# A change to a kernel

A Trainium2 kernel in raw Bass. Each change is traced through the code before it is run; then its result is given, and at the end why.

## The inputs

From the reference program:

~~~python
kernel_name = 'mk_cond_seq_d2_seqx_r4_7f09a1'
~~~

The reference program's inputs, by name, type and shape:

~~~text
x: float32 [4, 512, 256]
cond_2048: float32 [4, 512]
mask_BxS_ff1: float32 [4, 512]
L0_cond_pos: float32 [512, 1, 32]
L0_cond_rms_w: float32 [256]
L0_cond_w_cond: float32 [512, 512]
L0_cond_w_qkv: float32 [256, 768]
L0_cond_w_out: float32 [256, 256]
L1_cond_norm_w: float32 [256]
L1_cond_norm_b: float32 [256]
L1_cond_q_w: float32 [256, 256]
L1_cond_q_b: float32 [256]
L1_cond_k_w: float32 [256, 256]
L1_cond_k_b: float32 [256]
L1_cond_v_w: float32 [256, 256]
L1_cond_v_b: float32 [256]
L1_cond_emb_w: float32 [512, 512]
L1_cond_emb_b: float32 [512]
L1_cond_sb_norm_w: float32 [256]
L1_cond_sb_norm_b: float32 [256]
L1_cond_out_w: float32 [256, 256]
L1_cond_out_b: float32 [256]
~~~

## The kernel

This version passes the check below. Parts that the changes do not touch are left out, as marked.

~~~python
from contextlib import ExitStack
import concourse.bass as bass
from concourse import mybir
F32 = mybir.dt.float32
F16 = mybir.dt.float16
BF16 = mybir.dt.bfloat16
ALU = mybir.AluOpType
ACT = mybir.ActivationFunctionType
AX = mybir.AxisListType
P = 128
B, S, C, H = 4, 512, 256, 16
DH = C // H
HALF = DH // 2
TPB = S // P
NT = B * TPB
CT = C // P
COND = 2 * C
KC = COND // P
G = 4
NG = H // G
KT = TPB
W = DH + 1
W32 = 32
ROWS = 2 * 2 * DH
LAYERS = 2
GROUPS = LAYERS * B * NG
UNIT = 64.0
MASK_VALUE = 1e6
LOWEST = -3e38
NA, ND = 4, 3
SLOTS = 4
SHIFTS = 3
VALUES = 3
KEY_TILE = (("score", 1), ("score", 2), ("shift", 1), ("shift", 2), ("max", 1), ("pieces", None), ("output", None),
            ("max", 3), ("score", 0), ("score", 3), ("shift", 0), ("shift", 3), ("max", 0), ("maxima", None),
            ("values", None), ("max", 2))
RMS_W, NORM_W, NORM_B, Q_B, K_B, SBN_W, SBN_B, EMB_B, MASK = 0, 2, 4, 6, 8, 10, 12, 14, 18
VECS = MASK + NT
LAST = B - 1
def spread(pieces):
    table = {}
    for step, by_tile in pieces.items():
        for k, names in enumerate(by_tile):
            table[step, k] = names
    return table
def turn(kind, b):
    return ("turn", kind, b, 0), ("turn", kind, b, 1)
def qk(layer, b, *chunks):
    return tuple(("qk", layer, b, i) for i in chunks)
def v(layer, b):
    return ("v", layer, b, 0), ("v", layer, b, 1)
def y(layer, b):
    return ("y", layer, b, 0), ("y", layer, b, 1)
def maxima(n, j, *heads):
    return tuple(("max", n, j, h) for h in heads)
def some(*names):
    return tuple(("piece", name) for name in names)
def one(pair):
    return ((pair[0],), (pair[1],))
PIECES = {
# ... lines 61 to 63 left out
    3: ((("embed", 2),), (), (("embed", 3),), ()),
    4: (v(0, 3)[:1], (), (), ()),
}
for _b in range(B):
    _s = 5 + NG * _b
    _other = v(0, 3)[1:] if _b == 0 else v(1, _b - 1)[1:]
    PIECES[_s] = (turn("f0", _b), (), *one(y(0, _b)))
    PIECES[_s + 1] = (_other, (), (), ())
    PIECES[_s + 2] = (turn("p1", _b), qk(1, _b, 0), qk(1, _b, 1), qk(1, _b, 2))
    PIECES[_s + 3] = (qk(1, _b, 3), (), v(1, _b)[:1], ())
PIECES[20] = (qk(1, LAST, 3), (), v(1, LAST)[:1], v(1, LAST)[1:])
PIECES[22] = (*one(turn("f1", 0)), (), ())
PIECES[23] = ((), (), y(1, 0)[:1], ())
PIECES[24] = ((), (), (), y(1, 0)[1:])
PIECES[26] = (*one(turn("f1", 1)), (), ())
PIECES[27] = ((), (), y(1, 1)[:1], ())
PIECES[28] = ((), (), (), y(1, 1)[1:])
PIECES[30] = (*one(turn("f1", 2)), (), ())
PIECES[31] = ((), *one(y(1, 2)), ())
STATISTICS = {}
for _b in range(B):
    STATISTICS[5 + NG * _b, 3] = ("p1", _b, 0)
    STATISTICS[6 + NG * _b, 0] = ("p1", _b, 1)
for _b in range(B - 1):
    STATISTICS[20 + NG * _b, 3] = ("f1", _b, None)
PAIRS = TPB // 2
EARLY = (NG - 1) * G * DH
FIRST_BUSY = 14
LAST_BUSY = (14, 7)
LAST_HALVED = [(0, 1), (0, 0), (1, 0), (1, 1)]
PIECES = spread(PIECES)
OPENING = (
# ... lines 96 to 107 left out
ROW_SCORES = {(0, 0): ((1, 3),), (0, 1): ((2, 0), (2, 1)), (0, 2): ((2, 2),), (0, 3): ((2, 3),)}
for _s in range(1, GROUPS - 2):
    ROW_SCORES.update({(_s, k): ((_s + 2, k),) for k in range(KT)})
TURNED = 1
POOL_SHIFTS = list(range(22, GROUPS))
PARTS_AT = {-1: ((1, 0), (1, 1)), 0: ((1, 2), (1, 3)), 2: ((2, 0), (2, 1)), 3: ((2, 2), (2, 3)),
            5: ((3, 0), (3, 1)), 6: ((3, 2), (3, 3))}
for _b in range(B):
    PARTS_AT[8 + NG * _b] = ((B + _b, 0), (B + _b, 1))
    PARTS_AT[9 + NG * _b] = ((B + _b, 2), (B + _b, 3))
HIGH_BEHIND = [("qk", 0, 0, 2), ("turn", "p0", 1, 0), ("turn", "p0", 1, 1), ("v", 0, 0, 1)]
OUT_AT = {25: 0, 29: 1, 32: 2}
USES = [("p0", 0), ("p0", 1), ("p0", 2), ("p0", 3), ("f0", 0), ("p1", 0), ("f0", 1), ("p1", 1), ("f0", 2), ("p1", 2),
        ("f0", 3), ("p1", 3), ("f1", 0), ("f1", 1), ("f1", 2), ("f1", 3)]
NORMAL = [u for u in USES if u[0] != "f0"]
def exists(group):
    return 0 <= group < GROUPS
def row_scores(s, k):
    return ROW_SCORES.get((s, k), ())
def key_tile(s, k):
    for op, h in KEY_TILE:
# ... lines 129 to 132 left out
                yield op, n, j, h
        if op == "pieces":
            if (s, k) in STATISTICS:
                yield ("statistics",) + STATISTICS[s, k]
            for piece in PIECES.get((s, k), ()):
                yield "piece", piece
        if op == "output" and k == 2 and s:
            yield op, s - 1
        if op == "maxima" and k == TURNED and exists(s + 1):
            yield op, s + 1
        if op == "values" and (s or k):
            yield (op, s, k - 1) if k else (op, s - 1, KT - 1)
def order():
    yield from OPENING
    for s in range(GROUPS):
        for k in range(KT):
            yield from key_tile(s, k)
# ... lines 150 to 163 left out
A, D = places()
SCORED = [h for op, h in KEY_TILE if op == "shift"]
MAXED = [h for op, h in KEY_TILE if op == "max"]
def scored(s, k):
    return A["score", s, k, SCORED[-1]] + 1
def maxed(s):
    return D["max", s, KT - 1, MAXED[-1]] + 1
def turned(use):
    return (D if use[0] == "f1" else A)[("turn",) + use + (CT - 1,)] + 1
def await_turned(engine, q, use):
    engine.wait_ge(q.d_made if use[0] == "f1" else q.a_made, turned(use))
def await_read(engine, q, use):
    kind, b = USES[use]
    layer = int(kind[1])
    if kind[0] == "p":
        engine.wait_ge(q.a_made, max(A["v", layer, b, 1], A["qk", layer, b, 3]) + 1)
    else:
        engine.wait_ge(q.d_made, D["y", layer, b, 1] + 1)
def await_shift(engine, q, n):
    if n in POOL_SHIFTS:
        engine.wait_ge(q.pool_shift, POOL_SHIFTS.index(n) + 1)
    else:
        engine.wait_ge(q.shift_made, dve_shifts(n))
def dve_shifts(n):
    return n + 1 - len([i for i in POOL_SHIFTS if i <= n])
def pair(p):
    return range(2 * p, 2 * p + 2)
def columns(p):
    return slice(2 * p * P, (2 * p + 2) * P)
def last_normal(m):
    return m.XN[(len(NORMAL) - 1) % 2]
def sum_bank(m, t):
    return m.d_banks[t] if t < ND else m.ACC
def last_tokens(m):
    return m.xT[(len(USES) - 1) % 2]
# ... lines 199 to 202 left out
def build(nc, x, condT, mask, tables, vecs, w_cond, w_qkv, w_out, w_qkv1, v_b, emb_w, out_w, out_b, out):
# ... lines 204 to 207 left out
    with ExitStack() as ctx:
        def sb(name, shape, dt=F32):
            return ctx.enter_context(nc.sbuf_tensor(name, shape, dt))
        bank = [ctx.enter_context(nc.psum_tensor(f"bank{i}", [P, 512], F32))[:, :] for i in range(8)]
        m.a_banks, m.d_banks, m.ACC = bank[0:NA], bank[NA:NA + ND], bank[NA + ND]
        m.X = sb("X", [P, NT, C])
        m.O = [sb(f"O{i}", [P, TPB, C]) for i in range(2)]
        m.XN = [sb(f"XN{i}", [P, TPB, C]) for i in range(2)]
        m.xT = [sb(f"xT{i}", [P, CT, 512]) for i in range(2)]
        m.q_s = [sb(f"q_s{i}", [P, 2, 512], F16) for i in range(SLOTS)]
        m.k_s = [sb(f"k_s{i}", [P, 2, 512], F16) for i in range(SLOTS)]
        m.v_aug = [sb(f"v_aug{i}", [P, KT, H, W]) for i in range(VALUES)]
        m.probs = [sb(f"probs{i}", [P, G, 512]) for i in range(KT)]
        m.oT = sb("oT", [P, 512])
        m.kx = sb("kx", [P, B, 512], F16)
        m.kx0 = sb("kx0", [P, P], F16)
        m.idle = sb("idle", [P, 512], F16)
        m.shift = [sb(f"shift{i}", [P, 2, 512], F16) for i in range(SHIFTS)]
        m.row_max = [sb(f"row_max{i}", [P, 2, 2, KT]) for i in range(2)]
# ... lines 227 to 230 left out
        m.inv_sum = sb("inv_sum", [P, KT, G, 1])
# ... lines 232 to 257 left out
        m.rstd = {kind: sb(f"rstd_{kind}", [P, NT]) for kind in ("p0", "p1", "f1")}
        m.tables = sb("tables", [P, 4, 512])
        m.cos, m.sin = [m.tables[:, i, :] for i in range(2)], [m.tables[:, 2 + i, :] for i in range(2)]
        m.halved, m.tanh = [m.tables[:, i, :] for i in range(2)], [m.tables[:, 2 + i, :] for i in range(2)]
        m.plain = [[sb(f"plain{u}{i}", [P, 2, 512]) for i in range(2)] for u in range(2)]
        m.roped = [[sb(f"roped{e}{i}", [P, 512]) for i in range(2)] for e in range(2)]
        m.parts = sb("parts", [P, 2, 4, 512], F16)
        m.v_tmp = sb("v_tmp", [P, TPB, C])
        m.v_bias = sb("v_bias", [P, C])
        m.q_dram = nc.dram_tensor("q_parts", [LAYERS * B, H, 2, 2, DH, S], F16, kind="Internal").ap()
        m.k_dram = nc.dram_tensor("k_parts", [LAYERS * B, H, 2, 2, DH, S], F16, kind="Internal").ap()
        def sem(name):
            return ctx.enter_context(nc.semaphore(name))
        q.a_made = sem("a_made")
        q.a_done = sem("a_done")
        q.d_made = sem("d_made")
        q.d_done = sem("d_done")
        q.values_done = sem("values_done")
        q.acc_copied = sem("acc_copied")
        q.shift_high = sem("shift_high")
        q.shift_made = sem("shift_made")
        q.pool_shift = sem("pool_shift")
        q.pool_high = sem("pool_high")
        q.inv_made = sem("inv_made")
        q.xn_made = sem("xn_made")
        q.xn0_made = sem("xn0_made")
        q.part_pool = sem("part_pool")
        q.part_dve = sem("part_dve")
# ... lines 286 to 305 left out
        q.ident_made = sem("ident_made")
# ... lines 307 to 340 left out
        def _(pe):
            tensor(nc, pe, m, q)
        @block.scalar
        def _(act):
            scalar(act, m, q)
        @block.vector
        def _(dve):
            vector(dve, m, q)
        @block.gpsimd
        def _(pool):
            gpsimd(pool, m, q)
        @block.sync
        def _(sp):
            sync(sp, m, q)
def a_bank(m, place):
    return m.a_banks[place % NA]
def d_bank(m, place):
    return m.d_banks[place % ND]
def chunk_out(pu):
    return 64 * (pu + 1)
def half(h):
    i, a = divmod(h, 2)
    return i, slice(ROWS * a, ROWS * (a + 1))
def tensor(nc, pe, m, q):
    def a_free(place):
        if place >= NA:
            pe.wait_ge(q.a_done, place - NA + 1)
        return a_bank(m, place)
    def d_free(place):
        if place >= ND:
            pe.wait_ge(q.d_done, place - ND + 1)
        return d_bank(m, place)
    def score(s, k, h):
        slot, keys = s % SLOTS, slice(k * P, (k + 1) * P)
        i, rows = half(h)
        bank = a_free(A["score", s, k, h])
        nc.tensor.matmul(bank, m.k_s[slot][rows, i, keys], m.q_s[slot][rows, i, :], start=True, stop=False)
    def shift(s, k, h):
        layer, b = s // (B * NG), s // NG % B
        i, rows = half(h)
        if k == 0 and h == SCORED[0]:
            pe.wait_ge(q.shift_in[s % SHIFTS], 32 * (s // SHIFTS + 1))
            pe.wait_ge(q.units_made, 6)
            if layer and b == 0:
                pe.wait_ge(q.mask_rows, 64)
        keys = m.kx[rows, b, k * P:(k + 1) * P] if layer else m.kx0[rows, :]
        nc.tensor.matmul(a_bank(m, A["score", s, k, h]), keys, m.shift[s % SHIFTS][rows, i, :],
                         start=False, stop=True).then_inc(q.a_made, 1)
    def row_score(n, k, h):
        slot, queries = n % SLOTS, slice(k * P, (k + 1) * P)
        i, rows = half(h)
        if k == 0 and h == MAXED[0]:
            pe.wait_ge(q.operands_in[slot], 32 * (n // SLOTS + 1))
        bank = d_free(D["max", n, k, h])
        nc.tensor.matmul(bank, m.q_s[slot][rows, i, queries], m.k_s[slot][rows, i, :],
                         start=True, stop=True).then_inc(q.d_made, 1)
    def values(s, k):
        pu, g = divmod(s, NG)
        if k == 0:
# ... lines 400 to 404 left out
            if g == 0 and pu < B:
                pe.wait_ge(q.a_done, A["v", 0, pu, 1] + 1)
            elif g == 0:
                pe.wait_ge(q.v_made, KT * (pu - B + 1))
        pe.wait_ge(q.a_done, scored(s, k))
        for h in range(G):
            last = nc.tensor.matmul(m.ACC[W32 * h:W32 * h + W, :], m.v_aug[pu % VALUES][:, k, G * g + h, :],
# ... lines 412 to 414 left out
    def turn_shift(n):
        bank = a_free(A["shift", n]).bitcast(F16)
        await_shift(pe, q, n)
        nc.tensor.transpose(bank[0:G * 2 * KT, 0:P], m.neg_max[n % 2][:, :, :, :, :].rearrange("p a l i q -> p (a l i q)"),
                            m.ident16[:, :]).then_inc(q.a_made, 1)
    def turn_output(s):
        bank = d_free(D["output", s])
        pe.wait_ge(q.acc_copied, s + 1)
        for t in range(KT):
            last = nc.tensor.transpose(bank[:, t * P:(t + 1) * P], m.oT[:, t * P:(t + 1) * P], m.ident[:, :])
        last.then_inc(q.d_made, 1)
    def turn_tokens(piece):
        _, kind, b, h = piece
        bank = d_free(D[piece]) if kind == "f1" else a_free(A[piece])
        if kind == "f0":
            pe.wait_ge(q.d_done, D["output", NG * b + NG - 1] + 1)
            src = m.O[b % 2]
        else:
            n = NORMAL.index((kind, b))
            src = m.XN[n % 2]
            if h == 0 and n == 0:
                pe.wait_ge(q.ident_made, 4)
                pe.wait_ge(q.xn0_made, TPB)
            elif h == 0 and n == len(NORMAL) - 1:
                pe.wait_ge(q.xn0_made, 2 * TPB)
            elif h == 0:
                pe.wait_ge(q.xn_made, TPB * n)
        for t in range(TPB):
            last = nc.tensor.transpose(bank[:, t * P:(t + 1) * P], src[:, t, h * P:(h + 1) * P], m.ident[:, :])
        last.then_inc(q.d_made if kind == "f1" else q.a_made, 1)
    def queries_keys(piece):
        _, layer, b, i = piece
        use = USES.index((("p0", "p1")[layer], b))
        bank = a_free(A[piece])
        if i == 0:
            pe.wait_ge((q.w0_in, q.w1_in)[layer], 16)
            pe.wait_ge(q.a_done, turned(USES[use]))
        for k in range(CT):
            last = nc.tensor.matmul(bank, m.wqkv[layer][:, k, i * P:(i + 1) * P], m.xT[use % 2][:, k, :],
                                    start=(k == 0), stop=(k == CT - 1))
        last.then_inc(q.a_made, 1)
    def token_values(piece):
        _, layer, b, j = piece
        use = USES.index((("p0", "p1")[layer], b))
        bank = a_free(A[piece])
        for t in range(2):
            at = slice((2 * j + t) * P, (2 * j + t + 1) * P)
            for k in range(CT):
                last = nc.tensor.matmul(bank[:, t * C:(t + 1) * C], m.xT[use % 2][:, k, at],
                                        m.wqkv[layer][:, k, 2 * C:3 * C], start=(k == 0), stop=(k == CT - 1))
        last.then_inc(q.a_made, 1)
    def tokens_out(piece):
        _, layer, b, j = piece
        use = USES.index((("f0", "f1")[layer], b))
        bank = d_free(D[piece])
        if j == 0:
            pe.wait_ge(q.late_in, 64)
            if layer:
                pe.wait_ge(q.silu_made, CT * (b + 1))
            else:
                pe.wait_ge(q.a_done, turned(USES[use]))
        for t in range(2):
            at = slice((2 * j + t) * P, (2 * j + t + 1) * P)
            for k in range(CT):
                last = nc.tensor.matmul(bank[:, t * C:(t + 1) * C], m.xT[use % 2][:, k, at], m.wo[layer][:, k, :],
                                        start=(k == 0), stop=(k == CT - 1))
        last.then_inc(q.d_made, 1)
    def conditioning(piece, vector, chunks):
        bank = d_free(D[piece])
        for c in chunks:
            for k in range(KC):
                last = nc.tensor.matmul(bank[:, c * B:(c + 1) * B], m.wc[:, k, c * P:(c + 1) * P], vector[:, k, :],
                                        start=(k == 0), stop=(k == KC - 1))
        last.then_inc(q.d_made, 1)
    def keep_busy(count, bank):
        for _ in range(count):
            nc.tensor.matmul(bank, m.idle[:, 0:P], m.idle[:, :], start=True, stop=True)
    def last_batch():
        values(GROUPS - 1, KT - 1)
        pe.wait_ge(q.d_done, len(D))
        for p in range(PAIRS):
            pe.wait_ge(q.last_copied, p + 1)
# ... lines 497 to 553 left out
def scalar(act, m, q):
    def made(place):
        act.wait_ge(q.a_made, place + 1)
        return a_bank(m, place)
    def exponential(s, k, h):
        bank = made(A["score", s, k, h])
        if s and h == SCORED[0]:
            act.wait_ge(q.values_done, KT * (s - 1) + k + 1)
        act.activation(m.probs[k][:, h, :], bank, ACT.Exp, scale=1.0 if s >= B * NG else float(DH) ** -0.5)\
            .then_inc(q.a_done, 1)
    def copy_output(s):
        act.wait_ge(q.values_done, KT * (s + 1))
        if s:
            act.wait_ge(q.d_made, D["output", s - 1] + 1)
        act.activation(m.oT[:, :], m.ACC, ACT.Copy).then_inc(q.acc_copied, 1)
    def copy_shift(n):
        bank = made(A["shift", n]).bitcast(F16)
        if n >= 2:
            act.wait_ge(q.shift_in[(n - 2) % SHIFTS], 32 * ((n - 2) // SHIFTS + 1))
        act.activation(m.shift_rows[n % 2][:, :], bank[0:G * 2 * KT, 0:P], ACT.Copy).then_inc(q.a_done, 1)
    def tokens(piece):
        _, kind, b, h = piece
        use = USES.index((kind, b))
        if use >= 2 and kind != "f1":
            await_read(act, q, use - 2)
        to = m.xT[use % 2][:, h, :]
        if kind == "f1":
            act.wait_ge(q.d_done, D[piece] + 1)
            if b:
                act.wait_ge(q.silu_made, CT * (b - 1) + h + 1)
            act.activation(m.tanh[h], m.halved[h], ACT.Tanh).then_inc(q.tanh_made, 1)
            return
        bank = made(A[piece])
        if kind == "p0":
            act.wait_ge(q.d_done, D["modulate",] + 1)
            act.wait_ge(q.mod_made, CT)
            act.activation(to, bank, ACT.Identity, bias=m.mod0_shift[:, h, b:b + 1], scale=m.mod0_scale[:, h, b:b + 1])\
                .then_inc(q.a_done, 1)
        if kind == "f0":
            act.activation(to, bank, ACT.Copy).then_inc(q.a_done, 1)
        if kind == "p1":
            act.activation(to, bank, ACT.Identity, bias=m.vecs[:, NORM_B + h:NORM_B + h + 1],
                           scale=m.vecs[:, NORM_W + h:NORM_W + h + 1]).then_inc(q.a_done, 1)
    def queries_keys(piece):
        _, layer, b, i = piece
        pu, side = B * layer + b, i // 2
        bank = made(A[piece])
# ... lines 601 to 604 left out
        if layer:
            at = (K_B if side else Q_B) + i % 2
            act.activation(m.plain[pu % 2][side][:, i % 2, :], bank, ACT.Identity, bias=m.vecs[:, at:at + 1])\
                .then_inc(q.a_done, 1)
        else:
            act.activation(m.plain[pu % 2][side][:, i % 2, :], bank, ACT.Copy).then_inc(q.a_done, 1)
    def token_values(piece):
        _, layer, b, j = piece
        pu = B * layer + b
        bank = made(A[piece])
# ... lines 615 to 670 left out
def normal_tile(engine, m, kind, src, to, t, at):
    if kind == "p0":
        return engine.tensor_scalar(to[:, t, :], src[:, t, :], m.rstd[kind][:, at:at + 1], None, ALU.mult)
    return engine.tensor_scalar(to[:, t, :], src[:, t, :], m.moments[kind][:, at, 0:1], m.rstd[kind][:, at:at + 1],
                                ALU.subtract, ALU.mult)
def vector(dve, m, q):
    count = [0]
    def stat(ins):
        ins.then_inc(q.stat_step, 1)
        count[0] += 1
    def made(place):
        dve.wait_ge(q.d_made, place + 1)
        return d_bank(m, place)
    def maximum(n, k, h):
        bank = made(D["max", n, k, h])
        if k == 0 and n >= 2:
            await_shift(dve, q, n - 2)
        to = m.row_max[n % 2][:, h % 2, h // 2, k:k + 1]
        layer, b = n // (B * NG), n // NG % B
        if layer:
            if b == 0:
                dve.wait_ge(q.mask_step, 1)
            dve.tensor_tensor_reduce(m.masked[D["max", n, k, h] % ND][:, :], bank, m.mask_bias[:, b, :], 1.0, LOWEST, ALU.add, ALU.max, to)\
               .then_inc(q.d_done, 1)
        else:
            dve.tensor_reduce(to, bank, AX.X, ALU.max).then_inc(q.d_done, 1)
    def negate(n):
        dve.wait_ge(q.d_done, maxed(n))
        if n >= 2:
            dve.wait_ge(q.a_made, A["shift", n - 2] + 1)
        high, low = m.neg_max[n % 2][:, :, 0, :, :], m.neg_max[n % 2][:, :, 1, :, :]
        row_max = m.row_max[n % 2][:, :, :, :]
        dve.tensor_scalar(high, row_max, -1.0 / UNIT, None, ALU.mult).then_inc(q.shift_high, 1)
        dve.wait_ge(q.shift_high, dve_shifts(n))
        dve.scalar_tensor_tensor(low, row_max, -1.0 / UNIT, high, ALU.mult, ALU.subtract)\
           .then_inc(q.shift_made, 1)
    def write_output(s):
        pu, g = divmod(s, NG)
        bank = made(D["output", s]).rearrange("p (t h w) -> p t h w", t=KT, h=G)
        if g == 0 and 2 <= pu < B + 2:
            dve.wait_ge(q.a_made, turned(("f0", pu - 2)))
        if g == 0 and pu >= B + 2:
            dve.wait_ge(q.xn_made, TPB * NORMAL.index(("f1", pu - 2 - B)))
        if s:
            dve.wait_ge(q.d_done, D["output", s - 1] + 1)
        dve.reciprocal(m.inv_sum[:, :, :, :], bank[:, :, :, DH:DH + 1]).then_inc(q.inv_made, 1)
        dve.wait_ge(q.inv_made, s + 1)
        dve.tensor_tensor(m.O[pu % 2][:, :, g * G * DH:(g + 1) * G * DH].rearrange("p t (h d) -> p t h d", d=DH),
                          bank[:, :, :, 0:DH], m.inv_sum[:, :, :, :].broadcast_to([P, KT, G, DH]), ALU.mult)\
           .then_inc(q.d_done, 1)
    def statistics(kind, b, src, t0, tiles):
        for t in range(t0, t0 + tiles):
            stat(dve.bn_stats(m.stats[:, TPB * b + t, :], src(t)))
    def aggregate(kind, b):
        dve.wait_ge(q.stat_step, count[0])
        for t in range(TPB * b, TPB * b + TPB):
            dve.bn_aggr(m.moments[kind][:, t, :], m.stats[:, t, :]).then_inc(q.moments_made, 1)
    def residual(piece):
        _, layer, b, j = piece
        bank = made(D[piece])
        t = TPB * b + 2 * j
        to = m.X[:, t:t + 2, :]
        if layer:
            dve.wait_ge(q.bias_added, b + 1)
        else:
            dve.wait_ge(q.xn_made, TPB * max(b, 1))
        dve.tensor_tensor(to, bank.rearrange("p (t c) -> p t c", c=C), to, ALU.add).then_inc(q.d_done, 1)
    def take_statistics(kind, b, j):
        if kind == "p1":
            dve.wait_ge(q.d_done, D["y", 0, b, j] + 1)
            statistics(kind, b, lambda t: m.X[:, TPB * b + t, :], 2 * j, 2)
        else:
            dve.wait_ge(q.d_done, D["output", NG * (B + b) + NG - 1] + 1)
            statistics(kind, b, lambda t: m.O[b % 2][:, t, :], 0, TPB)
        if j != 0:
            aggregate(kind, b)
# ... lines 747 to 784 left out
    def rope_begin(i):
        side, two = divmod(i, 2)
        x, z = m.roped[0][i % 2], m.roped[1][i % 2]
        dve.wait_ge(q.a_done, A["qk", 0, 0, 2 * side + 1] + 1)
        if i >= 2:
            dve.wait_ge(q.part_dve, i - 1)
        dve.tensor_tensor(x[:, :], m.plain[0][side][:, two, :], m.cos[two], ALU.mult).then_inc(q.rope_dve, 1)
        dve.tensor_tensor(z[:, :], m.plain[0][side][:, 1 - two, :], m.sin[two], ALU.mult).then_inc(q.rope_dve, 1)
        dve.wait_ge(q.rope_dve, 3 * i + 2)
        dve.tensor_tensor(x[:, :], x[:, :], z[:, :], ALU.add if two else ALU.subtract).then_inc(q.rope_dve, 1)
    def rope_end(i):
        dve.wait_ge(q.high_made, i + 1)
        dve.tensor_tensor(m.parts[:, 1, i, :], m.roped[0][i % 2][:, :], m.parts[:, 0, i, :], ALU.subtract)\
           .then_inc(q.part_dve, 1)
    def modulate():
        bank = made(D["modulate",])[:, 0:KC * B].rearrange("p (k b) -> p k b", b=B)
        dve.wait_ge(q.vecs_in, 16)
        for h in range(CT):
            dve.tensor_scalar(m.mod0_scale[:, h, :], bank[:, h, :], 1.0, m.vecs[:, RMS_W + h:RMS_W + h + 1],
                              ALU.add, ALU.mult).then_inc(q.mod_made, 1)
        dve.tensor_copy(m.mod0_shift[:, :, :], bank[:, CT:2 * CT, :]).then_inc(q.d_done, 1)
    def halve(piece):
        _, _, b, h = piece
        bank = made(D[piece])
        dve.wait_ge(q.mod1_step, 7)
        dve.wait_ge(q.part_pool, 4 * (B - 1))
        if b:
            dve.wait_ge(q.silu_made, CT * (b - 1) + h + 1)
        dve.tensor_scalar(m.halved[h], bank, m.mod1[:, 0, h, b:b + 1], m.mod1[:, 1, h, b:b + 1], ALU.mult, ALU.add)\
           .then_inc(q.d_done, 1)
    def embed(piece):
        c = piece[1]
        bank = made(D[piece])
        dve.tensor_scalar(m.e[:, c, :], bank[:, c * B:(c + 1) * B], 0.5, m.vecs[:, EMB_B + c:EMB_B + c + 1],
                          ALU.mult, ALU.add).then_inc(q.d_done, 1)
    def last_batch():
        O = m.O[LAST % 2]
# ... lines 822 to 854 left out
        for p in range(PAIRS):
            for _, h in LAST_HALVED[CT * p:CT * (p + 1)]:
                if (p, h) != LAST_HALVED[0]:
                    dve.wait_ge(q.last_tanh, CT * p + h + 1)
                dve.tensor_scalar(m.halved[h][:, columns(p)], m.a_banks[CT * p + h][:, 0:2 * P], m.mod1[:, 0, h, LAST:B],
                                  m.mod1[:, 1, h, LAST:B], ALU.mult, ALU.add).then_inc(q.last_halved, 1)
            for h in range(CT):
                dve.wait_ge(q.last_halved, CT * (p + 1))
                dve.wait_ge(q.last_tanh, CT * p + h + 1)
                dve.scalar_tensor_tensor(last_tokens(m)[:, h, columns(p)], m.tanh[h][:, columns(p)], 1.0,
                                         m.halved[h][:, columns(p)], ALU.add, ALU.mult).then_inc(q.last_silu, 1)
        dve.wait_ge(q.bias_added, B)
        for t in range(TPB):
            to = m.X[:, TPB * LAST + t, :]
            dve.wait_ge(q.last_sum, t + 1)
            dve.tensor_tensor(to, sum_bank(m, t)[:, 0:C], to, ALU.add).then_inc(q.last_added, 1)
    opening()
    for op, *at in order():
        if op == "max":
            maximum(*at)
            n, j, h = at
            if (j, h) == (KT - 1, MAXED[-1]) and n not in POOL_SHIFTS:
                negate(n)
        if op == "output":
            write_output(*at)
            if at[0] == GROUPS - 2:
                dve.wait_ge(q.d_done, D["output", GROUPS - 2] + 1)
                for t in range(TPB):
                    dve.bn_stats(m.last_stats[:, t, 0, :], m.O[LAST % 2][:, t, 0:EARLY]).then_inc(q.last_step, 1)
        if op == "statistics":
            take_statistics(*at)
# ... lines 886 to 894 left out
def silu_ready(engine, q, piece):
    _, _, b, h = piece
    use = USES.index(("f1", b))
    engine.wait_ge(q.tanh_made, CT * b + h + 1)
    await_read(engine, q, use - 2)
    return use % 2, h
def gpsimd(pool, m, q):
    def normal(kind, b):
        n = NORMAL.index((kind, b))
        if kind == "p0":
            pool.wait_ge(q.rstd0_made, b + 1)
        if n >= 2:
            await_turned(pool, q, NORMAL[n - 2])
        src = m.O[b % 2] if kind == "f1" else m.X[:, TPB * b:TPB * b + TPB, :]
        for t in range(TPB):
            normal_tile(pool, m, kind, src, m.XN[n % 2], t, TPB * b + t).then_inc(q.xn_made, 1)
    def rstd(kind, b):
        n = (0 if kind == "p1" else B) + b
        at = slice(TPB * b, TPB * b + TPB)
        order = [("p1", i) for i in range(B)] + [("f1", i) for i in range(B)]
        pool.wait_ge(q.moments_made, TPB * (moments_order.index((kind, b)) + 1))
        done = rstd_order.index((kind, b))
        if done:
            pool.wait_ge(q.rstd_step, 2 * done)
        pool.tensor_scalar(m.spread[:, at], m.moments[kind][:, at, 1], 1e-5, None, ALU.add).then_inc(q.rstd_step, 1)
        pool.wait_ge(q.rstd_step, 2 * done + 1)
        pool.tensor_tensor(m.rstd[kind][:, at], m.spread[:, at], m.minus_half[:, at], ALU.pow).then_inc(q.rstd_step, 1)
        pool.wait_ge(q.rstd_step, 2 * done + 2)
    def split(pu, i):
        side, c = divmod(i, 2)
        layer, b = divmod(pu, B)
        n = 4 * (pu - 1) + i
        pool.wait_ge(q.a_done, A["qk", layer, b, i] + 1)
        pool.wait_ge(q.parts_out[i], chunk_out(pu - 1))
        pool.tensor_copy(m.parts[:, 0, i, :], m.plain[pu % 2][side][:, c, :]).then_inc(q.rope_pool, 1)
        pool.wait_ge(q.rope_pool, 16 * (B - 1) + 4 * (pu - B) + i + 1)
        pool.tensor_tensor(m.parts[:, 1, i, :], m.plain[pu % 2][side][:, c, :], m.parts[:, 0, i, :], ALU.subtract)\
            .then_inc(q.part_pool, 1)
    def rope(b, i):
        side, two = divmod(i, 2)
        n = 4 * (b - 1) + i
        x, z = m.roped[0][0], m.roped[1][0]
        pool.wait_ge(q.a_done, A["qk", 0, b, 2 * side + 1] + 1)
        pool.wait_ge(q.part_dve, 4)
        if n:
            pool.wait_ge(q.part_pool, n)
        pool.tensor_tensor(x[:, :], m.plain[b % 2][side][:, two, :], m.cos[two], ALU.mult).then_inc(q.rope_pool, 1)
        pool.tensor_tensor(z[:, :], m.plain[b % 2][side][:, 1 - two, :], m.sin[two], ALU.mult).then_inc(q.rope_pool, 1)
        pool.wait_ge(q.rope_pool, 4 * n + 2)
        pool.tensor_tensor(x[:, :], x[:, :], z[:, :], ALU.add if two else ALU.subtract).then_inc(q.rope_pool, 1)
        pool.wait_ge(q.rope_pool, 4 * n + 3)
        pool.wait_ge(q.parts_out[i], chunk_out(b - 1))
        pool.tensor_copy(m.parts[:, 0, i, :], x[:, :]).then_inc(q.rope_pool, 1)
        pool.wait_ge(q.rope_pool, 4 * n + 4)
        pool.tensor_tensor(m.parts[:, 1, i, :], x[:, :], m.parts[:, 0, i, :], ALU.subtract).then_inc(q.part_pool, 1)
    def add_bias(b, j):
        pu = B + b
        pool.wait_ge(q.a_done, A["v", 1, b, j] + 1)
        pool.wait_ge(q.v_half, 2 * b + j + 1)
        if j == 0:
            pool.wait_ge(q.values_done, KT * NG * (pu - VALUES + 1))
        for t in (2 * j, 2 * j + 1):
            at = MASK + TPB * b + t
            n = TPB * b + t
            if n:
                pool.wait_ge(q.v_made, n)
            pool.tensor_scalar(m.v_bias[:, :], m.vb_row[:, :], m.vecs[:, at:at + 1], None, ALU.mult)\
                .then_inc(q.bias_step, 1)
            pool.wait_ge(q.bias_step, n + 1)
            pool.tensor_tensor(m.v_aug[pu % VALUES][:, t, :, 0:DH],
                               m.v_bias[:, :].rearrange("p (h d) -> p h d", d=DH),
                               m.v_tmp[:, t, :].rearrange("p (h d) -> p h d", d=DH), ALU.add).then_inc(q.v_made, 1)
    moments_order = []
    for op, *at in order():
        if op == "statistics" and at[2] != 0:
            moments_order.append(tuple(at[:2]))
    rstd_order = [u for u in NORMAL if u[0] != "p0"]
    pool.memset(m.minus_half[:, :], -0.5).then_inc(q.ident_made, 1)
    pool.memset(m.ident[:, :], 0.0).then_inc(q.ident_made, 1)
    pool.wait_ge(q.ident_made, 2)
    pool.affine_select(out=m.ident[:, :], in_=m.ident[:, :], compare_op=ALU.not_equal, fill=1.0, base=0,
                       pattern=[[-1, P]], channel_multiplier=1).then_inc(q.ident_made, 1)
    pool.wait_ge(q.ident_made, 3)
    pool.tensor_copy(m.ident16[:, :], m.ident[:, :]).then_inc(q.ident_made, 1)
    for t in m.shift:
        pool.memset(t[:, :, :], UNIT).then_inc(q.consts_made, 1)
    for t in m.v_aug:
        pool.memset(t[:, :, :, DH:W], 1.0).then_inc(q.ones_made, 1)
    for n in range(B):
        at = slice(TPB * n, TPB * n + TPB)
        if n == B - 1:
            pool.wait_ge(q.part_dve, 4)
            normal("p0", 2)
        pool.wait_ge(q.p0_spread, 2 * n + 2)
# ... lines 989 to 993 left out
    pool.wait_ge(q.es_step, 2)
    pool.tensor_tensor(m.es[:, :, :], m.es[:, :, :], m.condT[:, :, :], ALU.mult).then_inc(q.es_step, 1)
    for b in range(1, B):
        for i in range(4):
            if b == 1 and i >= 2:
                pool.wait_ge(q.shift_made, i - 1)
            rope(b, i)
        if b == 1:
            pool.wait_ge(q.shift_made, 3)
            pool.wait_ge(q.mask_in, 32)
            pool.tensor_scalar(m.mask_bias[:, :, :], m.mask_bias[:, :, :], -1.0, MASK_VALUE, ALU.add, ALU.mult)\
                .then_inc(q.mask_step, 1)
            pool.tensor_scalar(m.mask_row[:, :], m.mask_row[:, :], -1.0, MASK_VALUE / UNIT, ALU.add, ALU.mult)\
                .then_inc(q.mask_step, 1)
# ... lines 1008 to 1012 left out
    def modulation():
        pool.wait_ge(q.d_done, D["embed", KC - 1] + 1)
        for h in range(CT):
            for n, at in enumerate((SBN_W, SBN_B)):
                pool.tensor_scalar(m.mod1[:, n, h, :], m.e[:, h, :], 1.0, m.vecs[:, at + h:at + h + 1],
                                   ALU.add, ALU.mult).then_inc(q.mod1_step, 1)
        pool.wait_ge(q.mod1_step, 4)
        pool.tensor_tensor(m.mod1[:, 1, :, :], m.mod1[:, 1, :, :], m.e[:, CT:2 * CT, :], ALU.add)\
            .then_inc(q.mod1_step, 1)
        pool.wait_ge(q.mod1_step, 5)
        for n in range(2):
            pool.tensor_scalar(m.mod1[:, n, :, :], m.mod1[:, n, :, :], 0.5, None, ALU.mult).then_inc(q.mod1_step, 1)
    def project(b):
        rstd("p1", b)
        normal("p1", b)
        at = m.X[:, TPB * b:TPB * b + TPB, :]
        pool.wait_ge(q.xn_made, TPB * NORMAL.index(("p1", b)))
        pool.tensor_tensor(at, at, m.ob_row[:, :].unsqueeze(1).broadcast_to([P, TPB, C]), ALU.add)\
            .then_inc(q.bias_added, 1)
        if b:
            add_bias(b - 1, 1)
        for i in range(4):
            split(B + b, i)
        add_bias(b, 0)
    pool.wait_ge(q.late_in, 64)
    modulation()
    for b in range(B):
        project(b)
    add_bias(LAST, 1)
    def negate(n):
        i = POOL_SHIFTS.index(n)
        pool.wait_ge(q.d_done, maxed(n))
        pool.wait_ge(q.a_made, A["shift", n - 2] + 1)
        if i:
            pool.wait_ge(q.pool_shift, i)
        high, low = m.neg_max[n % 2][:, :, 0, :, :], m.neg_max[n % 2][:, :, 1, :, :]
        pool.tensor_scalar(m.scaled[:, :, :, :], m.row_max[n % 2][:, :, :, :], -1.0 / UNIT, None, ALU.mult)\
            .then_inc(q.pool_high, 1)
        pool.wait_ge(q.pool_high, 2 * i + 1)
        pool.tensor_copy(high, m.scaled[:, :, :, :]).then_inc(q.pool_high, 1)
        pool.wait_ge(q.pool_high, 2 * i + 2)
        pool.tensor_tensor(low, m.scaled[:, :, :, :], high, ALU.subtract).then_inc(q.pool_shift, 1)
# ... lines 1055 to 1068 left out
        at = slice(2 * p, 2 * p + 2)
# ... lines 1070 to 1072 left out
def send_parts(engine, m, q, pu, i):
    for part in range(2):
        send_part(engine, m, q, pu, i, part)
def send_part(engine, m, q, pu, i, part):
    layer = pu // B
    heads = slice(8 * (i % 2), 8 * (i % 2) + 8) if layer else slice(0, H)
    dims = slice(0, DH) if layer else slice(HALF * (i % 2), HALF * (i % 2) + HALF)
    for copy in range(2):
        to = m.k_dram[pu, heads, copy, part, dims, :] if i >= 2 else m.q_dram[pu, heads, part, copy, dims, :]
        engine.dma_start(to, m.parts[:, part, i, :]).then_inc(q.parts_out[i], 16)
def sync(sp, m, q):
    def load_x(b):
        sp.dma_start(m.X[:, b * TPB:(b + 1) * TPB, :], m.x[b].rearrange("(t p) c -> p t c", p=P)).then_inc(q.x_in[b], 16)
    def parts(pu, i):
        sp.wait_ge(q.part_pool, 4 * (pu - 1) + i + 1)
        send_parts(sp, m, q, pu, i)
    def first_parts():
        for i in range(4):
            for part, made in ((0, q.high_made), (1, q.part_dve)):
                sp.wait_ge(made, i + 1)
                send_part(sp, m, q, 0, i, part)
        load_queries(0)
        for i in (2, 3):
            sp.wait_ge(q.parts_out[i], chunk_out(0))
        load_keys(0)
    def load_queries(n):
        if n == 0:
            for i in range(2):
                sp.wait_ge(q.parts_out[i], chunk_out(0))
        load(n, m.q_s, m.q_dram)
    def load_keys(n):
        load(n, m.k_s, m.k_dram)
    def load(n, to, parts_of):
        pu, g = divmod(n, NG)
        sp.dma_start(to[n % SLOTS][:, :, :], parts_of[pu, G * g:G * (g + 1)]
                     .rearrange("(i a) l u d t -> (a l u d) i t", a=2)).then_inc(q.operands_in[n % SLOTS], 16)
    def operands(n):
        pu, g = divmod(n, NG)
        for i in ((g // 2, 2 + g // 2) if pu >= B else range(4)):
            sp.wait_ge(q.parts_out[i], chunk_out(pu))
        if n >= SLOTS:
            sp.wait_ge(q.a_done, scored(n - SLOTS, KT - 1))
        load_queries(n)
        load_keys(n)
    def shift(n):
        sp.wait_ge(q.a_done, A["shift", n] + 1)
        if n >= SHIFTS:
            sp.wait_ge(q.a_done, scored(n - SHIFTS, KT - 1))
        for a in range(2):
            sp.dma_start(m.shift[n % SHIFTS][ROWS * a:ROWS * a + 2, :, :], m.shift_rows[n % 2][16 * a:16 * a + 16, :])\
                .then_inc(q.shift_in[n % SHIFTS], 16)
    def output(b, j):
        sp.wait_ge(q.d_done, D["y", 1, b, j] + 1)
        t = TPB * b + 2 * j
        sp.dma_start(m.out[b, 2 * j * P:(2 * j + 2) * P, :].rearrange("(t p) c -> p t c", p=P), m.X[:, t:t + 2, :])\
            .then_inc(q.y_out, 16)
    sp.dma_start(m.condT[:, :, :], m.in_condT).then_inc(q.cond_in, 16)
    load_x(0)
# ... lines 1131 to 1133 left out
    for i in range(4):
        sp.dma_start(m.tables[:, i, :], m.in_tables[i].unsqueeze(0).broadcast_to([H, HALF, S])).then_inc(q.tables_in, 16)
    for b in range(2, B):
        load_x(b)
# ... lines 1138 to 1146 left out
    first_parts()
    for n in range(1, 3):
        operands(n)
    for s in range(-1, GROUPS + 2):
        if s == -1:
            sp.wait_ge(q.consts_made, SHIFTS)
        if exists(s + 1):
            shift(s + 1)
        if s >= 0 and exists(s + 3):
            operands(s + 3)
        for pu, i in PARTS_AT.get(s, ()):
            parts(pu, i)
        if s == 2:
            sp.wait_ge(q.mask_step, 4)
            for a in range(2):
                for part in range(2):
                    row = ROWS * a + 2 + part
                    sp.dma_start(m.kx[row:row + 1, :, :], m.mask_part[part][:, :]).then_inc(q.mask_rows, 16)
        if s in OUT_AT:
            for j in range(2):
                output(OUT_AT[s], j)
    for t, tiles in ((0, 2), (2, 1), (3, 1)):
        sp.wait_ge(q.last_added, t + tiles)
        at = TPB * LAST + t
        sp.dma_start(m.out[LAST, t * P:(t + tiles) * P, :].rearrange("(t p) c -> p t c", p=P), m.X[:, at:at + tiles, :])\
            .then_inc(q.y_out, 16)
    sp.wait_ge(q.y_out, 16 * (2 * LAST + 3))
def kernel(**inputs):
    import numpy as np
    import concourse.bacc as bacc
    from concourse.bass_utils import run_bass_kernel_spmd
    def tiles(w):
        return w.reshape(-1, P, w.shape[1]).transpose(1, 0, 2)
    def columns(*vectors):
        return [a.reshape(-1, P).T for a in vectors]
# ... lines 1182 to 1198 left out
    for name, a in laid.items():
        a = np.ascontiguousarray(a)
        arrays[f"in_{name}"] = a
        args.append(nc.dram_tensor(f"in_{name}", a.shape, mybir.dt.from_np(a.dtype), kind="ExternalInput").ap())
    args.append(nc.dram_tensor("y", (B, S, C), F32, kind="ExternalOutput").ap())
# ... lines 1204 to 1207 left out
~~~

## The check

Each version is built for the chip and then run in the instruction-level simulator with its race detector on. The run must end, and the outputs must be finite and agree with the reference within bounds. A version can fail by a data race, a semaphore race, a deadlock, NaN or inf, wrong values, a read of memory that it has not written, or a refusal by the build. The simulator fills memory that was never written with NaN and refuses most reads of bytes that still belong to an earlier tile.

## Change 1, to the kernel above

~~~diff
--- before.py
+++ after.py
@@ -24,6 +24,7 @@
 ROWS = 2 * 2 * DH
 LAYERS = 2
 GROUPS = LAYERS * B * NG
+LAYER = B * NG
 UNIT = 64.0
 MASK_VALUE = 1e6
 LOWEST = -3e38
@@ -67,7 +68,7 @@
 for _b in range(B):
     _s = 5 + NG * _b
     _other = v(0, 3)[1:] if _b == 0 else v(1, _b - 1)[1:]
-    PIECES[_s] = (turn("f0", _b), (), *one(y(0, _b)))
+    PIECES[_s] = ((), (), *one(y(0, _b)))
     PIECES[_s + 1] = (_other, (), (), ())
     PIECES[_s + 2] = (turn("p1", _b), qk(1, _b, 0), qk(1, _b, 1), qk(1, _b, 2))
     PIECES[_s + 3] = (qk(1, _b, 3), (), v(1, _b)[:1], ())
@@ -136,8 +137,10 @@
                 yield ("statistics",) + STATISTICS[s, k]
             for piece in PIECES.get((s, k), ()):
                 yield "piece", piece
-        if op == "output" and k == 2 and s:
+        if op == "output" and k == 2 and s > LAYER:
             yield op, s - 1
+        if op == "output" and k == 2 and 0 < s <= LAYER:
+            yield "sums", s - 1
         if op == "maxima" and k == TURNED and exists(s + 1):
             yield op, s + 1
         if op == "values" and (s or k):
@@ -179,6 +182,12 @@
         engine.wait_ge(q.a_made, max(A["v", layer, b, 1], A["qk", layer, b, 3]) + 1)
     else:
         engine.wait_ge(q.d_made, D["y", layer, b, 1] + 1)
+def group_out(s):
+    return 16 * (G + 1) * (s + 1)
+def chunk_rows(g):
+    return slice(G * DH * (g % 2), G * DH * (g % 2 + 1))
+def normalised(b, c):
+    return CT * b + c + 1
 def await_shift(engine, q, n):
     if n in POOL_SHIFTS:
         engine.wait_ge(q.pool_shift, POOL_SHIFTS.index(n) + 1)
@@ -217,6 +226,7 @@
         m.q_s = [sb(f"q_s{i}", [P, 2, 512], F16) for i in range(SLOTS)]
         m.k_s = [sb(f"k_s{i}", [P, 2, 512], F16) for i in range(SLOTS)]
         m.v_aug = [sb(f"v_aug{i}", [P, KT, H, W]) for i in range(VALUES)]
+        m.raw = [t[:, :, :].rearrange("p t c -> p (t c)").rearrange("p (k n) -> p k n", k=CT) for t in m.O]
         m.probs = [sb(f"probs{i}", [P, G, 512]) for i in range(KT)]
         m.oT = sb("oT", [P, 512])
         m.kx = sb("kx", [P, B, 512], F16)
@@ -261,11 +271,14 @@
         m.halved, m.tanh = [m.tables[:, i, :] for i in range(2)], [m.tables[:, 2 + i, :] for i in range(2)]
         m.plain = [[sb(f"plain{u}{i}", [P, 2, 512]) for i in range(2)] for u in range(2)]
         m.roped = [[sb(f"roped{e}{i}", [P, 512]) for i in range(2)] for e in range(2)]
+        m.inverse = [m.roped[0][1], m.roped[1][1]]
+        m.sums = sb("sums", [P, KT * G])
         m.parts = sb("parts", [P, 2, 4, 512], F16)
         m.v_tmp = sb("v_tmp", [P, TPB, C])
         m.v_bias = sb("v_bias", [P, C])
         m.q_dram = nc.dram_tensor("q_parts", [LAYERS * B, H, 2, 2, DH, S], F16, kind="Internal").ap()
         m.k_dram = nc.dram_tensor("k_parts", [LAYERS * B, H, 2, 2, DH, S], F16, kind="Internal").ap()
+        m.inv_dram = nc.dram_tensor("inverses", [B * NG, G, S], F32, kind="Internal").ap()
         def sem(name):
             return ctx.enter_context(nc.semaphore(name))
         q.a_made = sem("a_made")
@@ -274,6 +287,10 @@
         q.d_done = sem("d_done")
         q.values_done = sem("values_done")
         q.acc_copied = sem("acc_copied")
+        q.output_out = sem("output_out")
+        q.inv_out = sem("inv_out")
+        q.inv_in = sem("inv_in")
+        q.divided = sem("divided")
         q.shift_high = sem("shift_high")
         q.shift_made = sem("shift_made")
         q.pool_shift = sem("pool_shift")
@@ -426,19 +443,15 @@
     def turn_tokens(piece):
         _, kind, b, h = piece
         bank = d_free(D[piece]) if kind == "f1" else a_free(A[piece])
-        if kind == "f0":
-            pe.wait_ge(q.d_done, D["output", NG * b + NG - 1] + 1)
-            src = m.O[b % 2]
-        else:
-            n = NORMAL.index((kind, b))
-            src = m.XN[n % 2]
-            if h == 0 and n == 0:
-                pe.wait_ge(q.ident_made, 4)
-                pe.wait_ge(q.xn0_made, TPB)
-            elif h == 0 and n == len(NORMAL) - 1:
-                pe.wait_ge(q.xn0_made, 2 * TPB)
-            elif h == 0:
-                pe.wait_ge(q.xn_made, TPB * n)
+        n = NORMAL.index((kind, b))
+        src = m.XN[n % 2]
+        if h == 0 and n == 0:
+            pe.wait_ge(q.ident_made, 4)
+            pe.wait_ge(q.xn0_made, TPB)
+        elif h == 0 and n == len(NORMAL) - 1:
+            pe.wait_ge(q.xn0_made, 2 * TPB)
+        elif h == 0:
+            pe.wait_ge(q.xn_made, TPB * n)
         for t in range(TPB):
             last = nc.tensor.transpose(bank[:, t * P:(t + 1) * P], src[:, t, h * P:(h + 1) * P], m.ident[:, :])
         last.then_inc(q.d_made if kind == "f1" else q.a_made, 1)
@@ -472,7 +485,7 @@
             if layer:
                 pe.wait_ge(q.silu_made, CT * (b + 1))
             else:
-                pe.wait_ge(q.a_done, turned(USES[use]))
+                pe.wait_ge(q.divided, normalised(b, CT - 1))
         for t in range(2):
             at = slice((2 * j + t) * P, (2 * j + t + 1) * P)
             for k in range(CT):
@@ -563,8 +576,10 @@
             .then_inc(q.a_done, 1)
     def copy_output(s):
         act.wait_ge(q.values_done, KT * (s + 1))
-        if s:
+        if s > LAYER:
             act.wait_ge(q.d_made, D["output", s - 1] + 1)
+        elif s:
+            act.wait_ge(q.output_out, group_out(s - 1))
         act.activation(m.oT[:, :], m.ACC, ACT.Copy).then_inc(q.acc_copied, 1)
     def copy_shift(n):
         bank = made(A["shift", n]).bitcast(F16)
@@ -589,8 +604,6 @@
             act.wait_ge(q.mod_made, CT)
             act.activation(to, bank, ACT.Identity, bias=m.mod0_shift[:, h, b:b + 1], scale=m.mod0_scale[:, h, b:b + 1])\
                 .then_inc(q.a_done, 1)
-        if kind == "f0":
-            act.activation(to, bank, ACT.Copy).then_inc(q.a_done, 1)
         if kind == "p1":
             act.activation(to, bank, ACT.Identity, bias=m.vecs[:, NORM_B + h:NORM_B + h + 1],
                            scale=m.vecs[:, NORM_W + h:NORM_W + h + 1]).then_inc(q.a_done, 1)
@@ -704,14 +717,21 @@
         dve.wait_ge(q.shift_high, dve_shifts(n))
         dve.scalar_tensor_tensor(low, row_max, -1.0 / UNIT, high, ALU.mult, ALU.subtract)\
            .then_inc(q.shift_made, 1)
+    def invert(s):
+        dve.wait_ge(q.output_out, group_out(s))
+        if s:
+            dve.wait_ge(q.inv_out, 16 * s)
+        dve.reciprocal(m.inv_sum[:, :, :, :].rearrange("p t h w -> p (t h w)"), m.sums[:, :]).then_inc(q.inv_made, 1)
     def write_output(s):
         pu, g = divmod(s, NG)
         bank = made(D["output", s]).rearrange("p (t h w) -> p t h w", t=KT, h=G)
-        if g == 0 and 2 <= pu < B + 2:
-            dve.wait_ge(q.a_made, turned(("f0", pu - 2)))
+        if s == LAYER:
+            dve.wait_ge(q.inv_out, 16 * LAYER)
+        if g == 0 and pu < B + 2:
+            dve.wait_ge(q.divided, normalised(pu - 2, CT - 1))
         if g == 0 and pu >= B + 2:
             dve.wait_ge(q.xn_made, TPB * NORMAL.index(("f1", pu - 2 - B)))
-        if s:
+        if s > LAYER:
             dve.wait_ge(q.d_done, D["output", s - 1] + 1)
         dve.reciprocal(m.inv_sum[:, :, :, :], bank[:, :, :, DH:DH + 1]).then_inc(q.inv_made, 1)
         dve.wait_ge(q.inv_made, s + 1)
@@ -875,6 +895,8 @@
             n, j, h = at
             if (j, h) == (KT - 1, MAXED[-1]) and n not in POOL_SHIFTS:
                 negate(n)
+        if op == "sums":
+            invert(*at)
         if op == "output":
             write_output(*at)
             if at[0] == GROUPS - 2:
@@ -964,6 +986,13 @@
             pool.tensor_tensor(m.v_aug[pu % VALUES][:, t, :, 0:DH],
                                m.v_bias[:, :].rearrange("p (h d) -> p h d", d=DH),
                                m.v_tmp[:, t, :].rearrange("p (h d) -> p h d", d=DH), ALU.add).then_inc(q.v_made, 1)
+    def divide(b, c):
+        use = USES.index(("f0", b))
+        pool.wait_ge(q.output_out, group_out(NG * b + 2 * c + 1))
+        pool.wait_ge(q.inv_in, 16 * (NG * b + 2 * c + 2))
+        await_read(pool, q, use - 2)
+        pool.tensor_tensor(m.xT[use % 2][:, c, :], m.raw[b % 2][:, c, :], m.inverse[c][:, :], ALU.mult)\
+            .then_inc(q.divided, 1)
     moments_order = []
     for op, *at in order():
         if op == "statistics" and at[2] != 0:
@@ -998,6 +1027,8 @@
             if b == 1 and i >= 2:
                 pool.wait_ge(q.shift_made, i - 1)
             rope(b, i)
+            if b == B - 1 and i % 2:
+                divide(0, i // 2)
         if b == 1:
             pool.wait_ge(q.shift_made, 3)
             pool.wait_ge(q.mask_in, 32)
@@ -1025,6 +1056,8 @@
     def project(b):
         rstd("p1", b)
         normal("p1", b)
+        if b < LAST:
+            divide(b + 1, 0)
         at = m.X[:, TPB * b:TPB * b + TPB, :]
         pool.wait_ge(q.xn_made, TPB * NORMAL.index(("p1", b)))
         pool.tensor_tensor(at, at, m.ob_row[:, :].unsqueeze(1).broadcast_to([P, TPB, C]), ALU.add)\
@@ -1033,6 +1066,8 @@
             add_bias(b - 1, 1)
         for i in range(4):
             split(B + b, i)
+        if b < LAST:
+            divide(b + 1, 1)
         add_bias(b, 0)
     pool.wait_ge(q.late_in, 64)
     modulation()
@@ -1121,6 +1156,30 @@
         for a in range(2):
             sp.dma_start(m.shift[n % SHIFTS][ROWS * a:ROWS * a + 2, :, :], m.shift_rows[n % 2][16 * a:16 * a + 16, :])\
                 .then_inc(q.shift_in[n % SHIFTS], 16)
+    def raw_output(s):
+        b, g = divmod(s, NG)
+        sp.wait_ge(q.acc_copied, s + 1)
+        if b >= 2:
+            sp.wait_ge(q.divided, normalised(b - 2, g // 2))
+        if s:
+            sp.wait_ge(q.inv_made, s)
+        sp.dma_start(m.sums[:, :], m.oT[DH::W32, :].rearrange("h (c n) -> h c n", n=KT * G)).then_inc(q.output_out, 16)
+        first = chunk_rows(g).start
+        for h in range(G):
+            sp.dma_start(m.raw[b % 2][first + DH * h:first + DH * (h + 1), g // 2, :],
+                         m.oT[W32 * h:W32 * h + DH, :]).then_inc(q.output_out, 16)
+    def inverses_out(s):
+        sp.wait_ge(q.inv_made, s + 1)
+        sp.dma_start(m.inv_dram[s].rearrange("h (c n) -> (h c) n", n=KT * G),
+                     m.inv_sum[:, :, :, :].rearrange("p t h w -> p (t h w)")).then_inc(q.inv_out, 16)
+    def inverses_in(s):
+        b, g = divmod(s, NG)
+        sp.wait_ge(q.inv_out, 16 * (s + 1))
+        sp.wait_ge(q.part_dve, 4)
+        if g % 2 == 0 and b:
+            sp.wait_ge(q.divided, normalised(b - 1, g // 2))
+        sp.dma_start(m.inverse[g // 2][chunk_rows(g), :], m.inv_dram[s].unsqueeze(1).broadcast_to([G, DH, S]))\
+            .then_inc(q.inv_in, 16)
     def output(b, j):
         sp.wait_ge(q.d_done, D["y", 1, b, j] + 1)
         t = TPB * b + 2 * j
@@ -1150,12 +1209,18 @@
     for s in range(-1, GROUPS + 2):
         if s == -1:
             sp.wait_ge(q.consts_made, SHIFTS)
+        if 0 < s <= LAYER:
+            raw_output(s - 1)
         if exists(s + 1):
             shift(s + 1)
         if s >= 0 and exists(s + 3):
             operands(s + 3)
+        if 0 < s <= LAYER:
+            inverses_out(s - 1)
         for pu, i in PARTS_AT.get(s, ()):
             parts(pu, i)
+        if 0 < s <= LAYER:
+            inverses_in(s - 1)
         if s == 2:
             sp.wait_ge(q.mask_step, 4)
             for a in range(2):
~~~

### Trace

1. The diff, in order.
- `LAYER = 16`. The `f0` turns leave `PIECES`, so layer 0 loses its ("turn","f0",b,h) places in A.
- `key_tile` gives "sums" for groups 0..15 and "output" only from group 16.
- Helpers: `group_out(s)` = 80(s+1), `chunk_rows`, `normalised(b,c)` = 2b+c+1.
- `m.raw` is an alias of `m.O`; `m.inverse` is an alias of `roped[0][1]` and `roped[1][1]`; new `sums` [128,16] and `inv_dram`.
- Semaphores `output_out`, `inv_out`, `inv_in`, `divided`, one of each.
- PE loses the f0 branch, and y(0,b) waits on `divided`. ACT `copy_output` waits on `output_out` for s = 1..16, and the f0 copy goes.
- DVE gains `invert`; `write_output` has new waits. Pool gains `divide`. SP gains `raw_output`, `inverses_out`, `inverses_in` and their calls.
- Left out: `places`, the dispatch loops of PE and ACT and part of DVE's, and where `copy_output` is called. Nothing is decided from them.

2. Layout. Is `raw` what the projection wants? oT holds head h at rows 32h..32h+15 and its sum at 32h+16. `oT[DH::W32,:]` takes partitions 16, 48, 80, 112. 4×32×16 = 2048 elements fill `sums` [128,16] with partition 32h+c. `inv_dram[s]` viewed as (h c) n has stride 16 per partition, so the inverse for head h, token 16c+n returns to its place. `inverse` rows `chunk_rows(g)` hold 64 = 4×16 rows. Raw row 64(g%2)+16h+d in chunk g//2 is channel 64g+16h+d. The three agree.

3. `sums` and `inv_sum`. Group 0: `raw_output(0)` waits `acc_copied` 1; `invert(0)` waits `output_out` 80. Group 7: `raw_output` waits `inv_made` 7 before rewriting sums, and `invert(7)` waits `inv_out` 112 before rewriting inv_sum. Group 16: `write_output` waits `inv_out` 256, then `inv_made` 17, and the count stands at 16 before its own reciprocal. These reuses are ordered.

4. `output_out`. Could increments of group s+1 fill the wait for group s? Five DMAs give 80. `raw_output(s+1)` needs `acc_copied` s+2, and `copy_output(s+1)` first waits `group_out(s)`. Group 1's increments cannot start before 80 is full; `copy_output(16)` waits 1280. This closes. `inv_out` closes likewise: `invert(s)` waits 16s before the next inverse is stored.

5. O and xT reuse. `raw_output` for b = 2 waits `normalised(0,g//2)`, that is 1 or 2; b = 3 waits 3 or 4. `write_output(16)` waits `divided` 6 and `write_output(20)` waits 8, the last readers of O[0] and O[1]. `divide(0,c)` has use 4 and `await_read` of use 2 (p0, batch 2); `divide(1,c)` has use 6 and waits for y(0,0,1); use 10 waits for y(0,2,1). PE reads xT after `divided` 2b+2. Ordered.

6. The alias of `roped`. DVE uses index 1 for odd i in `rope_begin`; `inverses_in` waits `part_dve` 4, after all four `rope_end`. Pool's rope uses only `roped[0][0]` and `roped[1][0]`. The printed lines do not overlap with the inverse buffers.

7. Hang? `divide(0,0)` follows `rope(3,1)` and needs SP trip s = 2, whose parts are (2,0),(2,1), already made. `divide(0,1)` follows `rope(3,3)` and needs trip 4. PE's y(0,0) at (5,2) waits `divided` 2. `divide(1,1)` follows the splits of unit 4 and needs SP trip 8, whose `PARTS_AT[8]` needs just those splits; qk(1,0,3) is at (8,0), before PE's wait at (9,2). The last, `divide(3,1)`, needs trip 16 with parts (6,0),(6,1), split earlier in `project(2)`. y(0,3) is at step 17. No cycle shows.

8. `inverse` rewriting. For b ≥ 1 and even g, `inverses_in` waits `normalised(b-1,g//2)`: group 4 waits 1, group 6 waits 2. The odd g follows on SP in program order and inherits the wait. Write after read is covered.

9. `inv_in`. Does the value 16(4b+2c+2) prove that both halves of `inverse[c]` landed? For `divide(0,0)` the wait is 32, meant for groups 0 and 1. Group 1's DMA is issued at trip 2, group 2's at trip 3. Group 2's waits are `inv_out` 48, `part_dve` 4, and no `divided` since b = 0. Through `invert(2)` and `raw_output(2)` the chain reaches `output_out`, `acc_copied`, `inv_made` and `inv_out`; none of these waits for `inv_in`. So group 2's load may be in flight together with group 1's. With group 0 at 16, eight increments from group 1 and eight from group 2 make 32, or sixteen from group 2 alone.

10. Does the shared SP queue order them? The Trainium skill's DMA page says completion is not FIFO per issuing engine, and that two in-flight DMAs on one semaphore can meet a wait before the earlier has landed; it asks for one semaphore per in-flight slot. Slots 0 and 1 of `inverse` share one here, while `shift_in` and `operands_in` have one per slot.

11. Is it only the first batch? Middle trip b = 1: `divide(1,0)` waits 96 for groups 4 and 5. Group 6's load waits `divided` 2, met by `divide(0,1)`, which only proves 64. Groups 5 and 6 can both be in flight. Last: `divide(3,0)` waits 224 for groups 12, 13; group 14 waits `divided` 6, which proves 192. The c = 1 wait is different: group 4b+4 needs `divided` 2b+1, from `divide(b,0)`, which proves only 16(4b+2). Group 4 may thus also meet the 64 of `divide(0,1)` while group 3 is outstanding.

12. Weighing. Layout, buffer reuse through the other new semaphores and progress all hold. The wait in `divide` on `inv_in` can be met by increments of a later group's load, with nothing ordering them, and the protected read of `inverse[c]` then has no proof. That is present on the first batch and each later one. The forecast is that the race detector reports the semaphore first; the companion data race on `inverse` is its consequence. The remaining doubt is whether the detector treats loads on one SP queue as ordered.

Verdict before the run: it fails with a semaphore race (chance of passing: 30 in 100).

### Result

The version failed with a semaphore race.

~~~text
SemaphoreRace: SP (I-8232) increments semaphore 108:inv_in from 32 to 48 and is not ordered after Pool (I-7619)'s wait for it >= 32, which can be met by SP (I-8161) (incremented it to 16), SP (I-8194) (incremented it to 32) and also by SP (I-8194) (incremented it to 32) and this update: on hardware the wait may pass after either.
~~~

## Trying a fix

Step 9 found it: I-8161, I-8194 and I-8232 are the `inv_in` loads of groups 0, 1 and 2, and I-7619 is `divide(0,0)` waiting for 32. One semaphore per `inverse` slot is needed; the existing `divided` waits then order reuse.

~~~diff
--- before.py
+++ after.py
@@ -290,5 +290,5 @@
         q.output_out = sem("output_out")
         q.inv_out = sem("inv_out")
-        q.inv_in = sem("inv_in")
+        q.inv_in = [sem(f"inv_in{c}") for c in range(CT)]
         q.divided = sem("divided")
         q.shift_high = sem("shift_high")
@@ -990,5 +990,5 @@
         use = USES.index(("f0", b))
         pool.wait_ge(q.output_out, group_out(NG * b + 2 * c + 1))
-        pool.wait_ge(q.inv_in, 16 * (NG * b + 2 * c + 2))
+        pool.wait_ge(q.inv_in[c], 32 * (b + 1))
         await_read(pool, q, use - 2)
         pool.tensor_tensor(m.xT[use % 2][:, c, :], m.raw[b % 2][:, c, :], m.inverse[c][:, :], ALU.mult)\
@@ -1180,5 +1180,5 @@
             sp.wait_ge(q.divided, normalised(b - 1, g // 2))
         sp.dma_start(m.inverse[g // 2][chunk_rows(g), :], m.inv_dram[s].unsqueeze(1).broadcast_to([G, DH, S]))\
-            .then_inc(q.inv_in, 16)
+            .then_inc(q.inv_in[g // 2], 16)
     def output(b, j):
         sp.wait_ge(q.d_done, D["y", 1, b, j] + 1)
~~~

Each slot receives two loads per batch, so its count reaches exactly 32(b+1). The next batch's even load waits for `divided` from the divide that waited, and the odd load follows it on SP. One more semaphore is used; message index 108 is well below 256. No data changes place. The remaining risk is a later race or wrong value that the first stop hid; the other new counts recount as ordered. Chance of passing: 86 in 100.

The patched version passed the check.

The run confirms that the patched version passes with the counts split; it was not run on a chip. The patch cures the fault: a load into one slot can no longer help meet the wait for the other. It adds no wait and costs one semaphore. The three hunks were tested only together. The printed lines show no other place to mend.

## Why change 1 failed

When DMA transfers share one counting semaphore, an increment which a wait does not count must be ordered after that wait or after the increments which the wait counted. The rule comes from the message and from the Trainium skill's DMA page, by which completion is not FIFO per issuing engine. Before the change `write_output` normalised every group of layer 0 on DVE under its own `inv_made` wait, with no load to await. A chip could be harmed: `divide` may multiply by stale rows of `inverse[0]`.

The trace in hindsight. The forecast was right. Step 9 decided it, and step 10 gave the rule that makes SP queue order no defence. Recounted, 80 per group on `output_out`, 96 and 64 for batch 1, and 224 and 192 for batch 3 all agree with the code.

The end of step 11 is false, where group 4 helps to meet the 64 of `divide(0, 1)`. In `order()` the piece y(0,0,0) at (5,2) comes before "sums" for group 4. If the left-out part of the vector dispatch keeps that order, `invert(4)` runs only after `residual`, which needs PE's y(0,0,0), and PE issues that after `divided` 2. Group 4's load waits for `inv_out` 80, hence for `invert(4)`, so it is issued after that wait has passed. The same holds for groups 8 and 12 against `divide(1, 1)` and `divide(2, 1)`. The c = 0 cases stand, in the later batches too.

The result settles the doubt in step 12: the checker does not take the SP queue to order the increments of two loads. The companion data race on `inverse` was not reported; the patched version removes its cause too. Step 7's finding of no cycle rested partly on left-out dispatch lines, although step 1 ends by saying that nothing is decided from them; the passing run supports it for the patched version.

To carry over. When DMA transfers share one counting semaphore, check for each wait whether every increment that it does not count is ordered after that wait or after the increments that it counts. If not, add that order, or count each buffer on its own semaphore and check each of those counts in the same way.
